# Softmax denominators inverted once per attention unit, with the Pool engine's probability work regrouped around the single reciprocal

A Trainium2 kernel in raw Bass, reviewed for correctness before it was run.

## The reference

~~~python
import numpy as np
import jax
import jax.numpy as jnp
def _softmax(x, axis=-1):
    return jax.nn.softmax(x, axis=axis)
def _gelu(x):
    return jax.nn.gelu(x, approximate=True)
def _silu(x):
    return jax.nn.silu(x)
def _sigmoid(x):
    return jax.nn.sigmoid(x)
def _layernorm(x, axis=-1, eps=1e-05):
    m = jnp.mean(x, axis=axis, keepdims=True)
    v = jnp.var(x, axis=axis, keepdims=True)
    return (x - m) / jnp.sqrt(v + eps)
def _scatter_add(tgt, idx, src, axis=0):
    return tgt.at[idx].add(src)
def _segment_sum(src, seg, n):
    return jax.ops.segment_sum(src, seg, n)
kernel_name = 'mk_xattn_ffn_d2_seqx_r4_1ad2f1'
def setup_inputs(seed: int=0):
    np.random.seed(seed)
    _w = jnp.asarray
    def _rec_inputs():
        import jax
        import jax.numpy as jnp
        _rk = jax.random.key(seed)
        x = 7.22e-05 + 1 * jax.random.normal(jax.random.fold_in(_rk, 1), (32, 256, 256), jnp.float32)
        _lenS = 256 - jax.random.randint(jax.random.fold_in(_rk, 7), (32,), 0, max(1, 256 // 4) + 1, jnp.int32)
        _lenS2 = 77 - jax.random.randint(jax.random.fold_in(_rk, 8), (32,), 0, max(1, 77 // 4) + 1, jnp.int32)
        _ctx_768P = jax.random.normal(jax.random.fold_in(_rk, 11), (32, 16, 192), jnp.float32)
        _ctx_768c = jax.random.dirichlet(jax.random.fold_in(_rk, 511), 0.3 * jnp.ones((16,), jnp.float32), (32, 77))
        _ctx_768t = jnp.einsum('bsk,bkd->bsd', _ctx_768c, _ctx_768P)
        _ctx_768t = _ctx_768t * jax.lax.rsqrt(jnp.mean(jnp.square(_ctx_768t)) + 1e-12) * 0.953939
        ctx_768 = 2.09791e-05 + 1.00001 * (_ctx_768t + 0.3 * jax.random.normal(jax.random.fold_in(_rk, 611), (32, 77, 192), jnp.float32))
        return (x, ctx_768)
    x, ctx_768 = _rec_inputs()
    def _L0_xattn_setup():
        import jax, jax.numpy as jnp
        import numpy as np
        HEADS = 16
        DIM_HEAD = 64
        key = jax.random.key(seed)
        ks = jax.random.split(key, 7)
        B, Nq, Dq = (4, 512, 256)
        Nk, Dc = (256, 192)
        inner = HEADS * DIM_HEAD
        sq = 1.0 / np.sqrt(Dq)
        sc = 1.0 / np.sqrt(Dc)
        si = 1.0 / np.sqrt(inner)
        return {'x': jax.random.normal(ks[0], (B, Nq, Dq), dtype=jnp.float32), 'context': jax.random.normal(ks[1], (B, Nk, Dc), dtype=jnp.float32), 'Wq': jax.random.normal(ks[2], (Dq, inner), dtype=jnp.float32) * sq, 'Wk': jax.random.normal(ks[3], (Dc, inner), dtype=jnp.float32) * sc, 'Wv': jax.random.normal(ks[4], (Dc, inner), dtype=jnp.float32) * sc, 'Wo': jax.random.normal(ks[5], (inner, Dq), dtype=jnp.float32) * si, 'bo': jax.random.normal(ks[6], (Dq,), dtype=jnp.float32) * 0.01}
    _L0_xattn_all = _L0_xattn_setup()
    _L0_xattn_in = {k: v for k, v in _L0_xattn_all.items() if k in ('Wq', 'Wk', 'Wv', 'Wo', 'bo')}
    del _L0_xattn_all
    def _L0_ffn_setup():
        import jax, jax.numpy as jnp
        import numpy as np
        DIM = 256
        HIDDEN = 768
        SCALE = 1.0 / 127.0
        def _dequant(w_int, dtype):
            return w_int.astype(dtype) * jnp.asarray(SCALE, dtype)
        key = jax.random.key(seed)
        k_x, k_g, k_u, k_d = jax.random.split(key, 4)
        x = jax.random.normal(k_x, (4, 512, DIM), dtype=jnp.float32)
        w_gate = jax.random.randint(k_g, (HIDDEN, DIM), -127, 128, dtype=jnp.int32)
        w_up = jax.random.randint(k_u, (HIDDEN, DIM), -127, 128, dtype=jnp.int32)
        w_down = jax.random.randint(k_d, (DIM, HIDDEN), -127, 128, dtype=jnp.int32)
        return {'x': x, 'w_gate': w_gate, 'w_up': w_up, 'w_down': w_down}
    _L0_ffn_all = _L0_ffn_setup()
    _L0_ffn_in = {k: v for k, v in _L0_ffn_all.items() if k in ('w_gate', 'w_up', 'w_down')}
    del _L0_ffn_all
    def _L1_xattn_setup():
        import jax, jax.numpy as jnp
        import numpy as np
        HEADS = 16
        DIM_HEAD = 64
        key = jax.random.key(seed)
        ks = jax.random.split(key, 7)
        b, n, m = (2, 512, 256)
        query_dim, context_dim = (256, 192)
        inner = HEADS * DIM_HEAD
        s_q = 1.0 / np.sqrt(query_dim)
        s_c = 1.0 / np.sqrt(context_dim)
        s_i = 1.0 / np.sqrt(inner)
        return {'x': jax.random.normal(ks[0], (b, n, query_dim), jnp.float32), 'context': jax.random.normal(ks[1], (b, m, context_dim), jnp.float32), 'Wq': jax.random.normal(ks[2], (query_dim, inner), jnp.float32) * s_q, 'Wk': jax.random.normal(ks[3], (context_dim, inner), jnp.float32) * s_c, 'Wv': jax.random.normal(ks[4], (context_dim, inner), jnp.float32) * s_c, 'Wo': jax.random.normal(ks[5], (inner, query_dim), jnp.float32) * s_i, 'bo': jax.random.normal(ks[6], (query_dim,), jnp.float32) * 0.01}
    _L1_xattn_all = _L1_xattn_setup()
    _L1_xattn_in = {k: v for k, v in _L1_xattn_all.items() if k in ('Wq', 'Wk', 'Wv', 'Wo', 'bo')}
    del _L1_xattn_all
    def _L1_ffn_setup():
        import jax, jax.numpy as jnp
        import numpy as np
        INT8_MAX = 127.0
        def _absmax_scale(x, axes):
            amax = jnp.max(jnp.abs(x), axis=axes, keepdims=True)
            return jnp.maximum(amax, 1e-12) / INT8_MAX
        key = jax.random.key(seed)
        k1, k2 = jax.random.split(key)
        lhs = jax.random.normal(k1, (4, 2048, 256), dtype=jnp.float32)
        rhs = jax.random.normal(k2, (256, 256), dtype=jnp.float32)
        return {'lhs': lhs, 'rhs': rhs}
    _L1_ffn_all = _L1_ffn_setup()
    _L1_ffn_in = {k: v for k, v in _L1_ffn_all.items() if k in ('rhs',)}
    del _L1_ffn_all
    return {'x': x, 'ctx_768': ctx_768, 'L0_xattn_Wq': _L0_xattn_in['Wq'], 'L0_xattn_Wk': _L0_xattn_in['Wk'], 'L0_xattn_Wv': _L0_xattn_in['Wv'], 'L0_xattn_Wo': _L0_xattn_in['Wo'], 'L0_xattn_bo': _L0_xattn_in['bo'], 'L0_ffn_w_gate': _L0_ffn_in['w_gate'], 'L0_ffn_w_up': _L0_ffn_in['w_up'], 'L0_ffn_w_down': _L0_ffn_in['w_down'], 'L1_xattn_Wq': _L1_xattn_in['Wq'], 'L1_xattn_Wk': _L1_xattn_in['Wk'], 'L1_xattn_Wv': _L1_xattn_in['Wv'], 'L1_xattn_Wo': _L1_xattn_in['Wo'], 'L1_xattn_bo': _L1_xattn_in['bo'], 'L1_ffn_rhs': _L1_ffn_in['rhs']}
def reference(x, ctx_768, L0_xattn_Wq, L0_xattn_Wk, L0_xattn_Wv, L0_xattn_Wo, L0_xattn_bo, L0_ffn_w_gate, L0_ffn_w_up, L0_ffn_w_down, L1_xattn_Wq, L1_xattn_Wk, L1_xattn_Wv, L1_xattn_Wo, L1_xattn_bo, L1_ffn_rhs):
    import jax
    import jax.numpy as jnp
    def _L0_xattn_ref(x, context, Wq, Wk, Wv, Wo, bo):
        import jax, jax.numpy as jnp
        import numpy as np
        HEADS = 16
        DIM_HEAD = 64
        B, Nq, _ = x.shape
        Nk = context.shape[1]
        h, dh = (HEADS, DIM_HEAD)
        q = (x @ Wq).reshape(B, Nq, h, dh)
        k = (context @ Wk).reshape(B, Nk, h, dh)
        v = (context @ Wv).reshape(B, Nk, h, dh)
        scale = 1.0 / jnp.sqrt(jnp.asarray(dh, dtype=x.dtype))
        scores = jnp.einsum('bqhd,bkhd->bhqk', q, k) * scale
        attn = jax.nn.softmax(scores, axis=-1)
        out = jnp.einsum('bhqk,bkhd->bqhd', attn, v).reshape(B, Nq, h * dh)
        return out @ Wo + bo
    def _L0_ffn_ref(x, w_gate, w_up, w_down):
        import jax, jax.numpy as jnp
        import numpy as np
        DIM = 256
        HIDDEN = 768
        SCALE = 1.0 / 127.0
        def _dequant(w_int, dtype):
            return w_int.astype(dtype) * jnp.asarray(SCALE, dtype)
        wg = _dequant(w_gate, x.dtype)
        wu = _dequant(w_up, x.dtype)
        wd = _dequant(w_down, x.dtype)
        gate = jnp.einsum('bsd,hd->bsh', x, wg)
        up = jnp.einsum('bsd,hd->bsh', x, wu)
        h = jax.nn.silu(gate) * up
        return jnp.einsum('bsh,dh->bsd', h, wd)
    def _L1_xattn_ref(x, context, Wq, Wk, Wv, Wo, bo):
        import jax, jax.numpy as jnp
        import numpy as np
        HEADS = 16
        DIM_HEAD = 64
        b, n, _ = x.shape
        h, d = (HEADS, DIM_HEAD)
        scale = d ** (-0.5)
        q = (x @ Wq).reshape(b, n, h, d).transpose(0, 2, 1, 3)
        k = (context @ Wk).reshape(b, -1, h, d).transpose(0, 2, 1, 3)
        v = (context @ Wv).reshape(b, -1, h, d).transpose(0, 2, 1, 3)
        sim = jnp.einsum('bhid,bhjd->bhij', q, k) * scale
        attn = jax.nn.softmax(sim, axis=-1)
        out = jnp.einsum('bhij,bhjd->bhid', attn, v)
        out = out.transpose(0, 2, 1, 3).reshape(b, n, h * d)
        return out @ Wo + bo
    def _L1_ffn_ref(lhs, rhs):
        import jax, jax.numpy as jnp
        import numpy as np
        INT8_MAX = 127.0
        def _absmax_scale(x, axes):
            amax = jnp.max(jnp.abs(x), axis=axes, keepdims=True)
            return jnp.maximum(amax, 1e-12) / INT8_MAX
        lhs_scale = _absmax_scale(lhs, (2,))
        rhs_scale = _absmax_scale(rhs, (0,))
        q_lhs = jnp.clip(jnp.round(lhs / lhs_scale), -INT8_MAX, INT8_MAX).astype(jnp.int8)
        q_rhs = jnp.clip(jnp.round(rhs / rhs_scale), -INT8_MAX, INT8_MAX).astype(jnp.int8)
        acc = jax.lax.dot_general(q_lhs, q_rhs, (((2,), (0,)), ((), ())), preferred_element_type=jnp.int32)
        return acc.astype(jnp.float32) * lhs_scale * rhs_scale
    x = x + _L0_xattn_ref(_layernorm(x, axis=-1), ctx_768, L0_xattn_Wq, L0_xattn_Wk, L0_xattn_Wv, L0_xattn_Wo, L0_xattn_bo)
    x = x + _L0_ffn_ref(_layernorm(x, axis=-1), L0_ffn_w_gate, L0_ffn_w_up, L0_ffn_w_down)
    x = x + _L1_xattn_ref(_layernorm(x, axis=-1), ctx_768, L1_xattn_Wq, L1_xattn_Wk, L1_xattn_Wv, L1_xattn_Wo, L1_xattn_bo)
    x = x + _L1_ffn_ref(_layernorm(x, axis=-1), L1_ffn_rhs)
    return x
_drawn_inputs = setup_inputs
def setup_inputs(seed=0):
    import zlib
    import numpy as np
    out = dict(_drawn_inputs(seed))
    spreads = {}
    factors = {'L0_xattn_bo': 4.286,
     'L1_xattn_Wq': 8.0,
     'L1_xattn_Wk': 8.0,
     'L1_xattn_Wv': 8.0,
     'L1_xattn_Wo': 8.0,
     'L1_xattn_bo': 8.0,
     'L1_ffn_rhs': 3.421}
    for name, (base, spread) in spreads.items():
        noise = np.random.default_rng([zlib.crc32(name.encode()), seed]).standard_normal(out[name].shape)
        drawn = base * np.exp(spread * noise) if base else spread * noise
        out[name] = jnp.asarray(drawn.astype(out[name].dtype))
    for name, factor in factors.items():
        out[name] = (out[name] * factor).astype(out[name].dtype)
    return out
~~~

## The kernel before

This version passed the check below.

Parts that the change does not touch are left out, as marked.

~~~python
from contextlib import ExitStack
import numpy as np
import concourse.bass as bass
from concourse import mybir
ALU = mybir.AluOpType
ACT = mybir.ActivationFunctionType
F32 = mybir.dt.float32
F32R = mybir.dt.float32r
F16 = mybir.dt.float16
I32 = mybir.dt.int32
AX_X = mybir.AxisListType.X
P = 128
HEADS, DH = 16, 64
UNITS = 4
HPU = HEADS // UNITS
PPU = HPU // 2
EPS = 1e-5
INT8_MAX = 127.0
MAGIC = 1.5 * 2.0 ** 23
def xattn_ffn_kernel(nc, x, ctx, wq0, wk0, wv0, wo0, bo0, w_gate, w_up, w_down,
                     wq1, wk1, wv1, wo1, bo1, rhs, out):
    B, NQ, D = x.shape
    NK, DC = ctx.shape[1], ctx.shape[2]
    INNER = HEADS * DH
    HID = w_gate.shape[0]
    QT = NQ // P
    KT = D // P
    MT = INNER // P
    HC = HID // P
    HALF = MT // 2
    DCR = DC - P
    TOK = B * NK
    HB = 4
    HG = HB * NK
    GRP = 2 * HG
    NG = TOK // GRP
    SUB = [(0, P), (P, P), (2 * P, HG - 2 * P)]
    VR = (GRP + P - 1) // P
    SUBV = [(t * P, min(P, GRP - t * P)) for t in range(VR)]
    assert NG * GRP == TOK and DCR == 64 and KT == 2 and QT == 2 and HC == 6
    NB = 2 * B
    G_SCALE = 0.5 / INT8_MAX
    W_UP = 64.0
    Q_DOWN, O_DOWN = DH ** -0.5 / W_UP, 1.0 / W_UP
    H_UP = 0.5
    HID_SCALE = 0.5 * H_UP / INT8_MAX ** 2
    FFN_SCALE = 1.0 / (H_UP * INT8_MAX)
    stack = ExitStack()
    with stack:
        def sb(name, shape, dt, where=stack):
            return where.enter_context(nc.sbuf_tensor(name, shape, dt))
        def sem(name):
            return stack.enter_context(nc.semaphore(name))
        keys_d = [nc.dram_tensor(f"keys_{l}", (P, B, 2, 2, HALF, NK), F16).ap() for l in range(2)]
        vals_d = [nc.dram_tensor(f"vals_{l}", (2, TOK, INNER), F16).ap() for l in range(2)]
        mid_d = nc.dram_tensor("mid_x", (B, NQ, D), F32).ap()
        nrm_d = nc.dram_tensor("mid_n", (B, NQ, D), F32).ap()
# ... lines 58 to 77 left out
        psum = stack.enter_context(nc.psum_tensor("psum", [P, 8, 512], F32))
# ... lines 79 to 85 left out
        SC = psum[:, 0:2, 0:HPU * NK]
        OV = psum[:, 4, :].rearrange("p (a q) -> p a q", q=NQ)
        OV_END = psum[:, 0, :].rearrange("p (a q) -> p a q", q=NQ)
        OA = psum[:, 5, :].rearrange("p (t d) -> p t d", d=D)
        RG = [psum[:, i, :].rearrange("p (a q) -> p a q", q=NQ) for i in (6, 7, 2, 3)]
        FIRST = psum[:, 0, :].rearrange("p (a q) -> p a q", q=NQ)
# ... lines 92 to 158 left out
        NQO, NT = len(qo_items), len(turned)
# ... lines 160 to 172 left out
        HALVES = INNER // 512
        KVL = 2 * MT + VR * HALVES
        KVT = 2 * KVL
        RING = 4
        assert KVT % RING == 0
        LATE_AT = ((0, 0), (0, 1), (0, 2), (0, 3), (1, 1), (1, 3), (2, 0), (2, 1))
        LATE = len(LATE_AT)
        LATE_BASE = NG * KVT - LATE
        LATE_T = VR - LATE // HALVES
# ... lines 182 to 216 left out
        STORE_LATE = {(0, 3): 1, (1, 1): 2, (2, 1): 3, (2, 3): 4}
# ... lines 218 to 300 left out
        CONVERT_AT = {(1, 16): 0, (1, 20): 1, (1, 42): 2, (1, 46): 3, (2, 16): 4, (2, 20): 5}
        QO_AT = {(0, 43): 0, (0, 47): 1, (1, 6): 2, (1, 24): 3, (1, 50): 4, (2, 6): 5, (2, 24): 6, (3, 41): 7}
        QO_LOW_AT = {(i, j + 1): k for (i, j), k in QO_AT.items()}
        WEIGHT_AT = {5: 2, 9: 3, 17: 4, 20: 5}
        INTS_FROM = (KVL + 18, KVL + 23, KVT + 18, KVT + 23, KVT + 43, KVT + 48)
        WEIGHTS_AFTER = {(1, 0, 2): 0, (1, 0, 3): 1, (1, 1, 4): 2, (2, 0, 0): 3, (2, 0, 3): 5}
        SPLIT_AT = {(0, 20): 0, (0, 23): 1, (1, 29): 0, (1, 33): 1, (2, 29): 0, (2, 33): 1}
        with nc.Block() as block:
# ... lines 309 to 402 left out
            def _(pool):
# ... lines 404 to 430 left out
                def load_qo(k):
                    if k >= 4:
                        pool.wait_ge(s_wl, k - 3)
                    elif k >= 2:
                        pool.wait_ge(s_kl, k + 3)
                    d, src = qo_raw[k], qo_items[k][0]
# ... lines 437 to 518 left out
            def _(dve):
# ... lines 520 to 566 left out
                def scales_of_rhs():
# ... lines 568 to 573 left out
                    dve.wait_ge(s_rq, 2)
                    dve.reciprocal(r_inv[:, :], r_scale[:, :]).then_inc(s_rq, 1)
                    dve.wait_ge(s_rq, 3)
                    dve.wait_ge(s_kp, 6)
# ... lines 578 to 646 left out
            def _(pe):
# ... lines 648 to 672 left out
                def tile_product(i, j, l, kind, a, b):
# ... lines 674 to 678 left out
                    if l == 0 and kind == "k" and a == 0:
                        if i == 0:
                            pe.wait_ge(s_cl, 2 * b + 2)
                        elif b == 0:
                            pe.wait_ge(s_ctd, 16 * i)
                    pe.wait_ge(s_kvf, i * KVT + j + 1)
# ... lines 685 to 749 left out
        ex = [sb(f"ex{i}", [P, QT, HPU, NK], F32) for i in range(2)]
        den = [sb(f"den{i}", [P, QT, HPU], F32) for i in range(2)]
        rden = [sb(f"rden{i}", [P, QT, HPU], F32) for i in range(2)]
        pr = sb("pr", [P, QT, HPU, NK], F32)
        pT = [sb(f"pT_{i}", [P, 2, 2 * HPU, P], F16) for i in range(UNITS)]
# ... lines 755 to 784 left out
        s_sgo = sem("s_sgo")
        s_s, s_m, s_e, s_r = sem("s_s"), sem("s_m"), sem("s_e"), sem("s_r")
        s_p, s_ph, s_pl = sem("s_p"), sem("s_ph"), sem("s_pl")
        s_pt = [sem(f"s_pt{i}") for i in range(UNITS)]
# ... lines 789 to 811 left out
        def weighed(like, u):
            return OV_END if (like, u) == (NB, UNITS - 1) else OV
        FAR = range(-3, 4)
        def layers(h):
            return {d: (h + d) // B if 0 <= h + d < NB else None for d in FAR}
        LOW_DVE = (1, 4)
        LOW_POOL = tuple(c for c in range(HC) if c not in LOW_DVE)
# ... lines 819 to 858 left out
        last_use = [(("q", 2), -1), (("q", 3), -1), (("turned_x", 0), -1), None]
        for h in range(NB + 2):
            lay = layers(h)
            plan = {}
# ... lines 863 to 872 left out
        LOOPS = ((4, B - 4), (B + 4, NB - 4))
# ... lines 874 to 876 left out
        def bodies(eng, body, steps=(2, 2)):
            done = 0
            for (first, last), step in zip(LOOPS, steps):
# ... lines 880 to 884 left out
                done = last
            for h in range(done, NB + 2):
                body(h, h, *kinds[h])
        with nc.Block() as block:
            @block.sync
            def _(sp):
# ... lines 891 to 922 left out
                def body(h, like, lay, plan):
# ... lines 924 to 937 left out
                    for u in range(UNITS):
# ... lines 939 to 982 left out
                        if (like, u) in STORE_LATE:
                            store_late_values(STORE_LATE[like, u])
                for h in range(NB + 2):
                    body(h, h, *kinds[h])
                store_output(B - 1)
# ... lines 988 to 991 left out
            def _(pe):
                def scores(k, u, k_need):
                    pe.wait_ge(s_ql, k + 1)
                    pe.wait_ge(s_kb[u // 2], k_need)
                    after(pe, s_e, 2 * k)
                    pe.sem_inc(s_sgo, 1)
                    i = u % 2
# ... lines 999 to 1024 left out
                def weigh_values(k, u, v_need, p_need, o):
# ... lines 1026 to 1028 left out
                    else:
                        pe.wait_ge(s_e, QT * UNITS * NB)
                    pe.wait_ge(s_pt[u], p_need)
                    for a in range(PPU):
# ... lines 1033 to 1071 left out
                def body(h, like, lay, plan):
# ... lines 1073 to 1078 left out
                    for u in range(UNITS):
# ... lines 1080 to 1111 left out
                        if u == 3 and lay[-2] == 0:
                            gate_up(3, bank("gu", 3))
                        if (like, u) == (NB, 2):
                            weigh_values(n + u - 3, (u - 3) % UNITS, 16 * (h + (u - 3) // UNITS + 1),
                                         32 * (h + (u - 3) // UNITS + 1), OV_END)
# ... lines 1117 to 1120 left out
                        if u == 2 and lay[-2] == 1:
                            pe.wait_ge(s_qi, h - 1 - B)
                            turn(pe, as_f16(bank("turned_q", 0)), q_i).then_inc(s_qt, 1)
                        if three is not None and (like, u) != (NB, 2):
                            weigh_values(n + u - 3, (u - 3) % UNITS, 16 * (h + (u - 3) // UNITS + 1),
                                         32 * (h + (u - 3) // UNITS + 1), OV)
# ... lines 1127 to 1137 left out
            def _(act):
                def body(h, like, lay, plan):
# ... lines 1140 to 1153 left out
                    def high_probabilities(v, t):
                        k = UNITS * (NB - 1) + v
                        act.wait_ge(s_p, QT * k + t + 1)
                        act.wait_ge(s_pt[(v - 2) % UNITS], 32 * (NB - 1 + v // 2))
                        high(act, p16[v % 2][:, t, 0, :, 0:NK], pr[:, t, :, :]).then_inc(s_ph, 1)
                    def exponentials(k, i, t):
                        act.wait_ge(s_m, QT * k + t + 1)
                        after(act, s_p, QT * (k - 2) + t + 1)
                        for b in range(HPU):
                            last = act.activation(ex[i][:, t, b, :], SC[:, t, b * NK:(b + 1) * NK], ACT.Exp,
                                                  bias=nmax[i][:, t, b:b + 1], accum_out=den[i][:, t, b:b + 1])
                        last.then_inc(s_e, 1)
                    for u in range(UNITS):
                        if u == 0 and lay[-3] == 0:
                            high_hidden(3, h - 3)
                        if u == 3 and lay[2] == 0:
                            cast_rows(act, h + 2)
                        if u == 2 and lay[-2] == 0:
                            tanh_gate(0, h - 2)
                        if u == 3 and lay[-2] == 0:
                            high_hidden(0, h - 2)
                        if u == 3 and lay[-2] == 0:
                            high_hidden(1, h - 2)
                        if lay[-1] is not None:
                            act.wait_ge(s_pv, n + u - 3)
                            high(act, oT_h[u % 2][:, :, :], weighed(like, u)).then_inc(s_oh, 1)
                        if (like, u) == (NB, 0):
                            high_probabilities(2, 1)
                            high_probabilities(3, 0)
                        if (like, u) == (NB, 1):
                            high_probabilities(3, 1)
                        if late_tile(like, u) is not None:
                            e = late_tile(like, u)
                            if e % HALVES == 0:
                                act.wait_ge(s_sv[LATE_T + e // HALVES], 16 * 2 * (2 * NG - 1))
                            act.wait_ge(s_kv, LATE_BASE + e + 1)
                            high(act, late_place(0, e), late_bank(e), O_DOWN).then_inc(s_kvh, 1)
                        if u == 2 and lay[-2] == 1 and like <= NB:
                            act.wait_ge(s_li, h - 1 - B)
                            after(act, s_qi, h - 2 - B)
                            for t in range(QT):
                                act.activation(q_a[:, t, :], x2[:, t, :], ACT.Copy, scale=linv[:, t:t + 1],
                                               bias=MAGIC).then_inc(s_qa, 1)
                        if u == 0 and lay[-3] == 0:
                            tanh_gate(4, h - 3)
                        if u == 1 and lay[-3] == 0:
                            high_hidden(4, h - 3)
                        if lay[(u + 1) // UNITS] is not None:
                            act.wait_ge(s_q, n + u + 2)
                            after(act, s_s, QT * (n + u))
                            high(act, qT_h[(u + 1) % 2][:, :, :], RG[(u + 1) % 2], Q_DOWN).then_inc(s_qh, 1)
                        if u == 1 and lay[-3] == 0:
                            tanh_gate(5, h - 3)
                        if lay[0] is not None:
                            exponentials(n + u, u % 2, 0)
                        if u == 1 and lay[1] == 1:
                            act.wait_ge(s_xt, h + 3 - B)
                            high(act, turned_rows(like + 1, 0),
                                 bank("turned_x", 0).rearrange("p k (t q) -> p t k q", q=P)).then_inc(s_xh, 1)
                        if u == 2 and lay[2] == 0:
                            act.wait_ge(s_nmr[0], h + 2)
                            act.wait_ge(s_x16l, h + 1)
                            normalise(act, xn, x_in, rs1, 0, s_xn)
                        if u == 3 and lay[-2] == 0:
                            tanh_gate(2, h - 2)
                        if u == 3 and lay[-3] == 0:
                            act.wait_ge(s_nmr[2], h - 2)
                            act.wait_ge(s_ys, 16 * (h - 2))
                            normalise(act, yn, y, rs3, 2, s_yn)
                        if u == 3 and lay[-2] == 0:
                            tanh_gate(3, h - 2)
                        if lay[0] is not None:
                            exponentials(n + u, u % 2, 1)
                        if u == 1 and lay[-3] == 0:
                            high_hidden(5, h - 3)
                        if u == 0 and lay[-2] == 0:
                            act.wait_ge(s_x2, QT * (h - 1))
                            after(act, s_x2d, 16 * (h - 2))
                            high(act, x216[:, :, 0, :], x2[:, :, :]).then_inc(s_x216h, 1)
                        if u == 2 and lay[-2] == 0:
                            tanh_gate(1, h - 2)
                        if u == 3 and lay[-2] == 0:
                            high_hidden(2, h - 2)
                bodies(act, body, (1, 2))
            @block.vector
            def _(dve):
                def body(h, like, lay, plan):
                    n = UNITS * h
                    def bank(*use):
                        return RG[plan[use][0]]
                    def sigmoid_gate(c, b):
                        dve.wait_ge(s_th, HC * b + c + 1)
                        dve.scalar_tensor_tensor(out=sg[:, c % 2, :], in0=th[:, c % 2, :], scalar=1.0,
                                                 in1=bank("gu", c)[:, 0, :], op0=ALU.add,
                                                 op1=ALU.mult).then_inc(s_sg, 1)
                    def hidden(c, b):
                        o = bank("gu", c)
                        dve.wait_ge(s_sg, HC * b + c + 1)
                        if c == 1:
                            after(dve, s_hlp, len(LOW_POOL) * b)
                        elif c >= 2 and c - 2 in LOW_POOL:
                            dve.wait_ge(s_hlp, len(LOW_POOL) * b + LOW_POOL.index(c - 2) + 1)
                        dve.scalar_tensor_tensor(out=hf[:, c % 2, :], in0=o[:, 1, :], scalar=HID_SCALE,
                                                 in1=sg[:, c % 2, :], op0=ALU.mult, op1=ALU.mult).then_inc(s_hf, 1)
                    def low_hidden(c, b):
                        dve.wait_ge(s_hh, HC * b + c + 1)
                        low(dve, hT_l[:, c, :], hf[:, c % 2, :], hT_h[:, c, :]).then_inc(s_hld, 1)
                    def out_rows(t):
                        dve.wait_ge(s_d, QT * (h - 3) + t + 1)
                        dve.wait_ge(s_yx, h - 2)
                        dve.scalar_tensor_tensor(out=y[:, t, :], in0=bank("down", t)[:, 0, :], scalar=FFN_SCALE,
                                                 in1=y[:, t, :], op0=ALU.mult, op1=ALU.add).then_inc(s_yd, 1)
                    def quantising_scale(g):
                        dve.wait_ge(s_am, g + 1)
                        dve.tensor_scalar(lsc[:, :], (am_n if like == NB + 1 else am)[:, :], 1e-12, 1.0 / INT8_MAX, ALU.max,
                                          ALU.mult).then_inc(s_ls, 1)
                        dve.wait_ge(s_ls, g + 1)
                        dve.reciprocal(linv[:, :], lsc[:, :]).then_inc(s_li, 1)
                    def maxima(k, i, t):
                        dve.wait_ge(s_s, QT * k + t + 1)
                        dve.tensor_reduce(nmax[i][:, t, :], SC[:, t, :].rearrange("p (h k) -> p h k", k=NK), AX_X,
                                          ALU.max, negate=True).then_inc(s_m, 1)
                    def reciprocals(k, i, t):
                        dve.wait_ge(s_e, QT * k + t + 1)
                        dve.reciprocal(rden[i][:, t, :], den[i][:, t, :]).then_inc(s_r, 1)
                    for u in range(UNITS):
                        if u == 0 and lay[-2] == 0:
                            dve.wait_ge(s_x1, h - 1)
                            spreads(dve, x1, st2, s_st2)
                        if u == 2 and lay[2] == 0:
                            dve.wait_ge(s_x, 16 * (h + 3))
                            spreads(dve, x_in, st1, s_st)
                        if u == 2 and lay[2] == 0:
                            moments(dve, 0, st1, mv1, ve1, s_st, s_mv, h + 2)
                        if u == 2 and lay[-2] == 0:
                            sigmoid_gate(0, h - 2)
                        if u == 3 and lay[-3] == 0:
                            moments(dve, 2, st3, mv3, ve3, s_st3, s_mv3, h - 3)
                        if u == 3 and lay[2] == 0:
                            low_rows(dve, h + 2)
                        if lay[(u - 1) // UNITS] is not None:
                            reciprocals(n + u - 1, (u - 1) % 2, 1)
                        if lay[0] is not None:
                            maxima(n + u, u % 2, 0)
                        if u == 0 and lay[-2] == 0:
                            moments(dve, 1, st2, mv2, ve2, s_st2, s_mv2, h - 2)
                        if u == 2 and lay[-2] == 0:
                            hidden(0, h - 2)
                        if u == 2 and lay[-3] == 0:
                            out_rows(0)
                        if u == 2 and lay[2] == 0:
                            shift(dve, 0, mv1, rs1, h + 2)
                        if lay[-1] is not None:
                            dve.wait_ge(s_oh, n + u - 3)
                            low(dve, oT_l[u % 2][:, :, :], weighed(like, u), oT_h[u % 2][:, :, :]).then_inc(s_ol, 1)
                        if u == 2 and lay[-2] == 1:
                            dve.wait_ge(s_qa, QT * (h - 1 - B))
                            after(dve, s_qt, h - 2 - B)
                            dve.tensor_scalar(q_i[:, :, :], q_a[:, :, :], MAGIC + INT8_MAX, MAGIC,
                                              ALU.min, ALU.subtract).then_inc(s_qi, 1)
                        if lay[0] is not None:
                            maxima(n + u, u % 2, 1)
                        if u == 0 and lay[-2] == 1:
                            dve.wait_ge(s_x1, h - 1)
                            spreads(dve, x1, st2, s_st2)
                            moments(dve, 1, st2, mv2, ve2, s_st2, s_mv2, h - 2)
                        if u == 0 and like == NB + 1:
                            for t in range(QT):
                                dve.tensor_scalar(x2[:, t, :], x1[:, t, :], mv2[:, t, 0:1], None,
                                                  ALU.subtract).then_inc(s_x2, 1)
                            dve.wait_ge(s_x2, QT * (h - 1))
                            dve.tensor_reduce(am[:, :], x2[:, :, :], AX_X, ALU.max,
                                              apply_absolute_value=True).then_inc(s_end, 1)
                            dve.wait_ge(s_end, 1)
                            dve.wait_ge(s_inv[1], h - 1)
                            dve.tensor_tensor(am_n[:, :], am[:, :], rs2[:, :], ALU.mult).then_inc(s_am, 1)
                            quantising_scale(h - 2 - B)
                            dve.wait_ge(s_li, h - 1 - B)
                            dve.tensor_tensor(step_n[:, :], linv[:, :], rs2[:, :], ALU.mult).then_inc(s_end, 1)
                            dve.wait_ge(s_end, 2)
                            for t in range(QT):
                                dve.tensor_scalar(q_a[:, t, :], x2[:, t, :], step_n[:, t:t + 1], MAGIC, ALU.mult,
                                                  ALU.add).then_inc(s_qa, 1)
                        if late_tile(like, u) is not None:
                            e = late_tile(like, u)
                            dve.wait_ge(s_kvh, LATE_BASE + e + 1)
                            dve.scalar_tensor_tensor(out=late_place(1, e), in0=late_bank(e), scalar=O_DOWN,
                                                     in1=late_place(0, e), op0=ALU.mult,
                                                     op1=ALU.subtract).then_inc(s_kvf, 1)
                        if u == 1 and lay[-3] == 0:
                            low_hidden(4, h - 3)
                        if u == 1 and lay[-3] == 0:
                            sigmoid_gate(5, h - 3)
                        if u == 3 and lay[-3] == 0:
                            shift(dve, 2, mv3, rs3, h - 2)
                        if u == 1 and lay[-3] == 0:
                            hidden(5, h - 3)
                        if u == 0 and lay[-2] == 0:
                            normalise_rows(dve, 1, x2, x1, mv2, rs2, h - 1, s_x2)
                        if u == 3 and lay[-2] == 0:
                            low_hidden(1, h - 2)
                        if u == 0 and lay[-3] == 0:
                            sigmoid_gate(4, h - 3)
                        if lay[(u + 1) // UNITS] is not None:
                            dve.wait_ge(s_qh, n + u + 2)
                            low_q(dve, (u + 1) % 2, RG[(u + 1) % 2]).then_inc(s_ql, 1)
                        if u == 3 and lay[-2] == 1:
                            for t in range(QT):
                                dve.wait_ge(s_a1, QT * (h - 2 - B) + t + 1)
                                dve.scalar_tensor_tensor(out=ya[:, t, :], in0=bank("quant", t)[:, 0, :],
                                                         scalar=lsc[:, t:t + 1], in1=rhs_sb[:, :], op0=ALU.mult,
                                                         op1=ALU.mult).then_inc(s_ya, 1)
                        if u == 1 and lay[-2] == 1 and like <= NB:
                            normalise_rows(dve, 1, x2, x1, mv2, rs2, h - 1, s_x2)
                        if u == 1 and lay[1] == 1:
                            dve.wait_ge(s_xh, h + 3 - B)
                            low(dve, turned_rows(like + 1, 1),
                                bank("turned_x", 0).rearrange("p k (t q) -> p t k q", q=P),
                                turned_rows(like + 1, 0)).then_inc(s_xl, 1)
                        if u == 1 and lay[-2] == 1 and like <= NB:
                            dve.wait_ge(s_x2, QT * (h - 1))
                            dve.tensor_reduce(am[:, :], x2[:, :, :], AX_X, ALU.max,
                                              apply_absolute_value=True).then_inc(s_am, 1)
                            quantising_scale(h - 2 - B)
                        if u == 2 and lay[-1] == 1:
                            dve.wait_ge(s_xr, 16 * h)
                            bias = bo_b[lay[-1]][:, :].unsqueeze(1).to_broadcast([P, QT, D])
                            dve.tensor_tensor(x_res[:, :, :], x_res[:, :, :], bias, ALU.add).then_inc(s_xb, 1)
                        if u == 2 and lay[-2] == 1:
                            dve.wait_ge(s_qt, h - 1 - B)
                            after(dve, s_a1, QT * (h - 2 - B))
                            dve.tensor_scalar(qiT[:, :, :], as_f16(bank("turned_q", 0)), -INT8_MAX, None,
                                              ALU.max).then_inc(s_qe, 1)
                        if u == 2 and lay[-3] == 0:
                            out_rows(1)
                        if u == 0 and lay[-3] == 0:
                            hidden(4, h - 3)
                        if u == 3 and lay[-2] == 0:
                            sigmoid_gate(2, h - 2)
                            hidden(2, h - 2)
                            sigmoid_gate(3, h - 2)
                            hidden(3, h - 2)
                        if lay[0] is not None:
                            reciprocals(n + u, u % 2, 0)
                        if u == 0 and lay[-2] == 0:
                            dve.wait_ge(s_x216h, h - 1)
                            low(dve, x216[:, :, 1, :], x2[:, :, :], x216[:, :, 0, :]).then_inc(s_x216l, 1)
                        if u == 3 and lay[-2] == 1:
                            dve.wait_ge(s_ya, QT * (h - 1 - B))
                            after(dve, s_yo, 16 * (h - 2 - B))
                            dve.tensor_tensor(yo[:, :, :], ya[:, :, :], x1[:, :, :], ALU.add).then_inc(s_ysum, 1)
                        if u == 2 and lay[-3] == 0:
                            dve.wait_ge(s_yd, QT * (h - 2))
                            spreads(dve, y, st3, s_st3)
                        if u == 2 and lay[-2] == 0:
                            sigmoid_gate(1, h - 2)
                        if u == 2 and lay[-2] == 0:
                            hidden(1, h - 2)
                        if u == 3 and lay[-1] is not None:
                            dve.wait_ge(s_oa, h)
                            dve.wait_ge(s_xb, h)
                            after(dve, s_x2, QT * (h - 1))
                            if lay[-2] == 1:
                                dve.wait_ge(s_ysum, h - 1 - B)
                            if lay[-1] == 0 or like == B + 1:
                                after(dve, s_yx, h - 1)
                            dve.scalar_tensor_tensor(out=x1[:, :, :], in0=OA, scalar=O_DOWN, in1=x_res[:, :, :],
                                                     op0=ALU.mult, op1=ALU.add).then_inc(s_x1, 1)
                bodies(dve, body, (1, 2))
            @block.gpsimd
            def _(pool):
                def body(h, like, lay, plan):
                    def low_hidden(c, b):
                        pool.wait_ge(s_hh, HC * b + c + 1)
                        pool.tensor_tensor(hT_l[:, c, :], hf[:, c % 2, :], hT_h[:, c, :],
                                           ALU.subtract).then_inc(s_hlp, 1)
                    def weights_of(b, v, t):
                        k = UNITS * b + v
                        i = v % 2
                        pool.wait_ge(s_r, QT * k + t + 1)
                        after(pool, s_pl, QT * (k - 1) + t + 1)
                        r = rden[i][:, t, :].unsqueeze(2).to_broadcast([P, HPU, NK])
                        pool.tensor_tensor(pr[:, t, :, :], ex[i][:, t, :, :], r, ALU.mult).then_inc(s_p, 1)
                    def low_of(b, v, t):
                        d = p16[v % 2]
                        pool.wait_ge(s_ph, QT * (UNITS * b + v) + t + 1)
                        pool.tensor_tensor(d[:, t, 1, :, 0:NK], pr[:, t, :, :], d[:, t, 0, :, 0:NK],
                                           ALU.subtract).then_inc(s_pl, 1)
                    def probabilities(b, v, t, between=None):
                        k = UNITS * b + v
                        weights_of(b, v, t)
                        pool.wait_ge(s_p, QT * k + t + 1)
                        after(pool, s_pt[(v - 2) % UNITS], 32 * (b + v // 2))
                        pool.tensor_copy(p16[v % 2][:, t, 0, :, 0:NK], pr[:, t, :, :]).then_inc(s_ph, 1)
                        if between is not None:
                            low_hidden(*between)
                        low_of(b, v, t)
                    for u in range(UNITS):
                        if u == 0 and lay[-3] == 0:
                            low_hidden(2, h - 3)
                        if u == 2 and lay[-1] == 0:
                            pool.wait_ge(s_xr, 16 * h)
                            bias = bo_b[lay[-1]][:, :].unsqueeze(1).to_broadcast([P, QT, D])
                            pool.tensor_tensor(x_res[:, :, :], x_res[:, :, :], bias, ALU.add).then_inc(s_xb, 1)
                        if (like, u) == (NB - 1, 3):
                            weights_of(h, 2, 1)
                        elif (like, u) == (NB, 0):
                            weights_of(h - 1, 3, 1)
                            low_of(h - 1, 3, 0)
                            low_of(h - 1, 3, 1)
                        elif lay[(u - 1) // UNITS] is not None:
                            probabilities(h + (u - 1) // UNITS, (u - 1) % UNITS, 1,
                                          (5, h - 3) if u == 1 and lay[-3] == 0 else None)
                        elif u == 1 and lay[-3] == 0:
                            low_hidden(5, h - 3)
                        if u == 0 and lay[-3] == 0:
                            low_hidden(3, h - 3)
                        if u == 3 and lay[-2] == 0:
                            after(pool, s_y, 16 * (h - 1))
                            after(pool, s_yn, QT * (h - 2))
                            pool.wait_ge(s_x1, h - 1)
                            pool.tensor_copy(y[:, :, :], x1[:, :, :]).then_inc(s_yx, 1)
                        if u == 1 and lay[2] == 0:
                            inverse(pool, 0, ve1, rs1, h + 2)
                        if (like, u) == (NB - 1, 3):
                            weights_of(h, 3, 0)
                            low_of(h, 2, 1)
                        elif lay[0] is not None:
                            probabilities(h, u, 0)
                        if u == 2 and lay[-3] == 0:
                            inverse(pool, 2, ve3, rs3, h - 2)
                        if u == 2 and lay[-2] == 0:
                            low_hidden(0, h - 2)
                        if u == 3 and lay[-1] is not None:
                            inverse(pool, 1, ve2, rs2, h)
                for h in range(NB + 2):
                    body(h, h, *kinds[h])
_INS = ['x', 'ctx_768', 'L0_xattn_Wq', 'L0_xattn_Wk', 'L0_xattn_Wv', 'L0_xattn_Wo', 'L0_xattn_bo',
        'L0_ffn_w_gate', 'L0_ffn_w_up', 'L0_ffn_w_down', 'L1_xattn_Wq', 'L1_xattn_Wk', 'L1_xattn_Wv',
        'L1_xattn_Wo', 'L1_xattn_bo', 'L1_ffn_rhs']
_OUTS = [((32, 256, 256), 'float32')]
def kernel(**inputs):
    import numpy as _np
    import concourse.bacc as _bacc
    from concourse import mybir as _mybir
    from concourse.bass_utils import run_bass_kernel_spmd as _run
    nc = _bacc.Bacc("TRN2", target_bir_lowering=False, num_devices=1)
    arrays, args = {}, []
    for name in _INS:
        a = _np.ascontiguousarray(inputs[name])
        arrays[f"in_{name}_dram"] = a
        args.append(nc.dram_tensor(f"in_{name}_dram", a.shape, _mybir.dt.from_np(a.dtype), kind="ExternalInput").ap())
    for i, (shape, dtype) in enumerate(_OUTS):
        dt = _mybir.dt.from_np(_np.dtype(dtype))
        args.append(nc.dram_tensor(f"out_{i}_dram", shape, dt, kind="ExternalOutput").ap())
    xattn_ffn_kernel(nc, *args)
    r = _run(nc, [arrays], core_ids=[0])
    return r.results[0]["out_0_dram"]
~~~

## The change

The change replaces two half-size Vector reciprocals per attention unit with one over the whole `[P, QT, HPU]` denominator tile, saving a fixed instruction cost per unit. Semaphore `s_r` now counts units instead of half-units. The Pool engine's work on query half 0 moves from its own unit to the next one, just ahead of half 1, because both halves now become available together. The hand-written drain of the last units, where ScalarE takes over the fp16 rounding, is re-ordered to match.

~~~diff
--- before.py
+++ after.py
@@ -1272,11 +1272,11 @@
                     def maxima(k, i, t):
                         dve.wait_ge(s_s, QT * k + t + 1)
                         dve.tensor_reduce(nmax[i][:, t, :], SC[:, t, :].rearrange("p (h k) -> p h k", k=NK), AX_X,
                                           ALU.max, negate=True).then_inc(s_m, 1)
-                    def reciprocals(k, i, t):
-                        dve.wait_ge(s_e, QT * k + t + 1)
-                        dve.reciprocal(rden[i][:, t, :], den[i][:, t, :]).then_inc(s_r, 1)
+                    def reciprocals(k, i):
+                        dve.wait_ge(s_e, QT * k + 2)
+                        dve.reciprocal(rden[i][:, :, :], den[i][:, :, :]).then_inc(s_r, 1)
                     for u in range(UNITS):
                         if u == 0 and lay[-2] == 0:
                             dve.wait_ge(s_x1, h - 1)
                             spreads(dve, x1, st2, s_st2)
@@ -1291,9 +1291,9 @@
                             moments(dve, 2, st3, mv3, ve3, s_st3, s_mv3, h - 3)
                         if u == 3 and lay[2] == 0:
                             low_rows(dve, h + 2)
                         if lay[(u - 1) // UNITS] is not None:
-                            reciprocals(n + u - 1, (u - 1) % 2, 1)
+                            reciprocals(n + u - 1, (u - 1) % 2)
                         if lay[0] is not None:
                             maxima(n + u, u % 2, 0)
                         if u == 0 and lay[-2] == 0:
                             moments(dve, 1, st2, mv2, ve2, s_st2, s_mv2, h - 2)
@@ -1392,10 +1392,8 @@
                             sigmoid_gate(2, h - 2)
                             hidden(2, h - 2)
                             sigmoid_gate(3, h - 2)
                             hidden(3, h - 2)
-                        if lay[0] is not None:
-                            reciprocals(n + u, u % 2, 0)
                         if u == 0 and lay[-2] == 0:
                             dve.wait_ge(s_x216h, h - 1)
                             low(dve, x216[:, :, 1, :], x2[:, :, :], x216[:, :, 0, :]).then_inc(s_x216l, 1)
                         if u == 3 and lay[-2] == 1:
@@ -1429,9 +1427,9 @@
                                            ALU.subtract).then_inc(s_hlp, 1)
                     def weights_of(b, v, t):
                         k = UNITS * b + v
                         i = v % 2
-                        pool.wait_ge(s_r, QT * k + t + 1)
+                        pool.wait_ge(s_r, k + 1)
                         after(pool, s_pl, QT * (k - 1) + t + 1)
                         r = rden[i][:, t, :].unsqueeze(2).to_broadcast([P, HPU, NK])
                         pool.tensor_tensor(pr[:, t, :, :], ex[i][:, t, :, :], r, ALU.mult).then_inc(s_p, 1)
                     def low_of(b, v, t):
@@ -1450,16 +1448,20 @@
                         low_of(b, v, t)
                     for u in range(UNITS):
                         if u == 0 and lay[-3] == 0:
                             low_hidden(2, h - 3)
+                        if lay[(u - 1) // UNITS] is not None and (like, u) != (NB, 0):
+                            probabilities(h + (u - 1) // UNITS, (u - 1) % UNITS, 0)
                         if u == 2 and lay[-1] == 0:
                             pool.wait_ge(s_xr, 16 * h)
                             bias = bo_b[lay[-1]][:, :].unsqueeze(1).to_broadcast([P, QT, D])
                             pool.tensor_tensor(x_res[:, :, :], x_res[:, :, :], bias, ALU.add).then_inc(s_xb, 1)
                         if (like, u) == (NB - 1, 3):
                             weights_of(h, 2, 1)
                         elif (like, u) == (NB, 0):
+                            weights_of(h - 1, 3, 0)
                             weights_of(h - 1, 3, 1)
+                            low_of(h - 1, 2, 1)
                             low_of(h - 1, 3, 0)
                             low_of(h - 1, 3, 1)
                         elif lay[(u - 1) // UNITS] is not None:
                             probabilities(h + (u - 1) // UNITS, (u - 1) % UNITS, 1,
@@ -1474,13 +1476,8 @@
                             pool.wait_ge(s_x1, h - 1)
                             pool.tensor_copy(y[:, :, :], x1[:, :, :]).then_inc(s_yx, 1)
                         if u == 1 and lay[2] == 0:
                             inverse(pool, 0, ve1, rs1, h + 2)
-                        if (like, u) == (NB - 1, 3):
-                            weights_of(h, 3, 0)
-                            low_of(h, 2, 1)
-                        elif lay[0] is not None:
-                            probabilities(h, u, 0)
                         if u == 2 and lay[-3] == 0:
                             inverse(pool, 2, ve3, rs3, h - 2)
                         if u == 2 and lay[-2] == 0:
                             low_hidden(0, h - 2)
~~~

## The check

The check is the build for the chip, then a run in the instruction-level simulator with its race detector on. The run must end, and the outputs must be finite and agree with the reference within bounds. The ways it can end:

A. it passes
B. a data race: two accesses to the same memory (SBUF, PSUM or DRAM) that nothing orders, a PSUM bank conflict among them
C. a semaphore race: a wait that different increments can meet, or an increment or clear that is not ordered with a wait and can change what the wait sees
D. deadlock or hang: instructions wait on each other for ever, whether the build finds the cycle, the simulator stops, or the run times out
E. NaN or inf turns up in an output or on the way
F. wrong values: finite, but they differ from the reference by more than the check allows
G. a read of memory that was never written or still holds another tile's data, or an access out of bounds
H. the build refuses the kernel: no space, an operand or instruction that the hardware rules do not allow, or a check of the builder such as low-precision accumulation
I. the chip stops the program with an error

## The review, before the run

Constants: B = 32, NB = 64, UNITS = 4, QT = 2. Units are numbered k = 0..255.

**`den` and `rden`.** The merged reciprocal waits `s_e >= QT * k + 2`, so both halves of `den[i]` have been written. ACT rewrites `den[i]` and `ex[i]` for k+2 only after `after(act, s_p, QT * (k - 2) + t + 1)`. That means a Pool multiply of the earlier unit is done, hence its reciprocal too. `rden[i]` is overwritten for k only after `s_e` shows exponentials(k, 1). Those waited for `s_p >= QT * (k - 2) + 2`, so both old readers have finished. Safe.

**`s_r`.** There is one increment per unit, and `weights_of` waits `k + 1`. The call guarded by `lay[(u - 1) // UNITS]` runs for every k from 0 through 255, the last at h = 64, u = 0. The counts agree.

**Steady state.** At unit K the Pool handles (K-1, 0) and then (K-1, 1). Both need the reciprocal of K-1, which DVE issues in unit K before `maxima(K, 0)`. ACT's exponentials(K) need `s_p` for K-2, which the Pool gave in unit K-1. There is no cycle in the visible code. `s_p`, `s_ph` and `s_pl` still rise in (k, t) order. SP's transpose order is not shown, so its tolerance of a later half 0 cannot be closed.

**`p16`.** The `s_pt` waits of k-2 are unchanged on both Pool and ACT. Safe.

**`pr`, a single buffer.** `weights_of(k, t)` overwrites `pr[:, t]` and is guarded by `after(pool, s_pl, QT * (k - 1) + t + 1)`. So `low_of(k - 1, t)` must already have run. In the ordinary path `probabilities` ends with `low_of`, so this holds. The hand-written drain deserves the least trust.

Old drain order on Pool: `weights_of(2,1)`, `weights_of(3,0)`, `low_of(2,1)`, then `weights_of(3,1)`, `low_of(3,0)`, `low_of(3,1)`. `low_of(2,1)` precedes `weights_of(3,1)`.

New order:
- At (NB-1, 3): `probabilities(h, 2, 0)`, then `weights_of(h, 2, 1)`.
- At (NB, 0): `weights_of(h - 1, 3, 0)`, `weights_of(h - 1, 3, 1)`, `low_of(h - 1, 2, 1)`, `low_of(h - 1, 3, 0)`, `low_of(h - 1, 3, 1)`.

Counting `s_pl`:
- Units 0..253 give 508.
- `low_of` of (254, 0), inside `probabilities(h, 2, 0)`, gives 509.
- `weights_of(63, 3, 0)` has k = 255 and needs 2·254 + 1 = 509, so it passes.
- `weights_of(63, 3, 1)` needs 2·254 + 2 = 510.

The 510th increment belongs to `low_of(63, 2, 1)`, which is the next statement in the same Pool stream. No other visible engine increments `s_pl`: the ACT and DVE bodies are shown whole, and ACT's `high_probabilities` raises only `s_ph`. The Trainium skill's page "PSUM — Partial Sum Buffer" describes the GpSimd queue as strict FIFO, so the Pool waits on itself for ever.

ACT cannot free it. `high_probabilities(2, 1)` and `(3, 0)` have their `s_p` values of 510 and 511. `high_probabilities(3, 1)` needs `s_p` 512, which never comes. The probabilities of the last two units are never completed, so their value products and the last output rows cannot follow.

The wait is also needed. `low_of(2,1)` still reads `pr[:, 1]` of unit 254, so dropping the guard would subtract against unit 255's data. The cure is to put `low_of(h - 1, 2, 1)` before `weights_of(h - 1, 3, 1)`.

**Other classes.** The reciprocal's shapes match and are fp32 in SBUF. Its operands are fully written before it runs. The arithmetic per element is unchanged. No new PSUM access appears.

Chances: A 2%, B 2%, C 1%, D 92%, E 0.5%, F 1%, G 0.5%, H 0.5%, I 0.5%.

Forecast: D.

## The result

The version deadlocked.

~~~text
DeadlockException: Deadlock detected!
simulate(): machine quiescent with 35 timeline(s) still parked — deadlock:
  core 0 I-13739: parked on DeviceAcquire { device: Engine { engine: PE, component: WAIT_STAGE }, role: OTHER, parts: DeviceParts { mask: 65535, mode: 0 } }
  core 0 I-13739: parked on SemWait { wait: SyncWait { sync_type: semaphore, id: 206, ant_name: Some("s_pt2"), wait_mode: sem_ge_imm, wait_value: Some(2048), wait_reg: None }, receive_overhead_ns: 29 }
  core 0 I-13740: parked on DeviceAcquire { device: Engine { engine: PE, component: WAIT_STAGE }, role: OTHER, parts: DeviceParts { mask: 65535, mode: 0 } }
  core 0 I-13741: parked on DeviceAcquire { device: Engine { engine: PE, component: WAIT_STAGE }, role: OTHER, parts: DeviceParts { mask: 65535, mode: 0 } }
  core 0 I-13742: parked on DeviceAcquire { device: Engine { engine: PE, component: WAIT_STAGE }, role: OTHER, parts: DeviceParts { mask: 65535, mode: 0 } }
  core 0 I-13743: parked on DeviceAcquire { device: Engine { engine: PE, component: WAIT_STAGE }, role: OTHER, parts: DeviceParts { mask: 65535, mode: 0 } }
  core 0 I-13744: parked on DeviceAcquire { device: Engine { engine: PE, component: WAIT_STAGE }, role: OTHER, parts: DeviceParts { mask: 65535, mode: 0 } }
  core 0 I-13745: parked on DeviceAcquire { device: Engine { engine: PE, component: WAIT_STAGE }, role: OTHER, parts: DeviceParts { mask: 65535, mode: 0 } }
  core 0 I-13746: parked on DeviceAcquire { device: Engine { engine: PE, component: WAIT_STAGE }, role: OTHER, parts: DeviceParts { mask: 65535, mode: 0 } }
  core 0 I-15829: parked on SemWait { wait: SyncWait { sync_type: semaphore, id: 201, ant_name: Some("s_p"), wait_mode: sem_ge_imm, wait_value: Some(512), wait_reg: None }, receive_overhead_ns: 4 }
  core 0 I-17918: parked on SemWait { wait: SyncWait { sync_type: semaphore, id: 209, ant_name: Some("s_oh"), wait_mode: sem_ge_imm, wait_value: Some(255), wait_reg: None }, receive_overhead_ns: 7 }
  core 0 I-17920: parked on DeviceAcquire { device: Engine { engine: DVE, component: WAIT_STAGE }, role: OTHER, parts: DeviceParts { mask: 65535, mode: 0 } }
  core 0 I-22752: parked on SemWait { wait: SyncWait { sync_type: semaphore, id: 203, ant
~~~

## The repair

A later version passed the same check. Against the failing version:

~~~diff
--- before.py
+++ after.py
@@ -1453,20 +1453,20 @@
                             probabilities(h + (u - 1) // UNITS, (u - 1) % UNITS, 0)
                         if u == 2 and lay[-1] == 0:
                             pool.wait_ge(s_xr, 16 * h)
                             bias = bo_b[lay[-1]][:, :].unsqueeze(1).to_broadcast([P, QT, D])
                             pool.tensor_tensor(x_res[:, :, :], x_res[:, :, :], bias, ALU.add).then_inc(s_xb, 1)
                         if (like, u) == (NB - 1, 3):
                             weights_of(h, 2, 1)
                         elif (like, u) == (NB, 0):
                             weights_of(h - 1, 3, 0)
+                            low_of(h - 1, 2, 1)
                             weights_of(h - 1, 3, 1)
-                            low_of(h - 1, 2, 1)
                             low_of(h - 1, 3, 0)
                             low_of(h - 1, 3, 1)
                         elif lay[(u - 1) // UNITS] is not None:
                             probabilities(h + (u - 1) // UNITS, (u - 1) % UNITS, 1,
                                           (5, h - 3) if u == 1 and lay[-3] == 0 else None)
                         elif u == 1 and lay[-3] == 0:
                             low_hidden(5, h - 3)
                         if u == 0 and lay[-3] == 0:
                             low_hidden(3, h - 3)
~~~

## Why

The fault is the statement order of the Pool engine's drain at `(like, u) == (NB, 0)`:

- `weights_of(h - 1, 3, 0)`
- `weights_of(h - 1, 3, 1)`
- `low_of(h - 1, 2, 1)`
- `low_of(h - 1, 3, 0)`
- `low_of(h - 1, 3, 1)`

`pr` has one slot per query half, so `weights_of` protects it with `after(pool, s_pl, QT * (k - 1) + t + 1)`. Each `low_of` raises `s_pl` by one. With B = 32, NB = 64, UNITS = 4 and QT = 2, the last unit is k = 255.

Units 0 to 253 raise `s_pl` to 508. At (63, 3), `probabilities(h, 2, 0)` runs its `low_of` and makes it 509, and `weights_of(h, 2, 1)` then fills `pr[:, 1]` for unit 254. At (64, 0), `weights_of(h - 1, 3, 0)` needs 2·254 + 1 = 509 and passes, making `s_p` 511. `weights_of(h - 1, 3, 1)` needs 2·254 + 2 = 510.

In code order the waiter, `weights_of(h - 1, 3, 1)`, stands first. The statement that should give increment 510, `low_of(h - 1, 2, 1)`, stands directly after it in the same Pool stream. The Pool therefore waits for a statement it has not reached.

The parked waits in the message follow from this.

- `s_p` at 512: ACT's `high_probabilities(3, 1)` at (64, 1) waits for 2·255 + 1 + 1 = 512. The blocked multiply would have supplied it.
- `s_pt2` at 2048: PE's `weigh_values` at (64, 1) is for unit (1 - 3) % 4 = 2 of h = 63, with a need of 32·(64 - 1 + 1) = 2048. Those are the transposed probabilities of unit 254, whose low half for t = 1 is the `low_of` never reached.
- `s_oh` at 255: DVE waits for n + u - 3 = 255 at (64, 2). ACT would raise it at (64, 2), but is held at (64, 1) by the wait on 512.

The last printed line breaks off at semaphore id 203. `s_p` is 201 and `s_pt2` is 206, and `s_ph`, `s_pl`, `s_pt0` and `s_pt1` are declared between them, so 203 fits `s_pl`. Its wait value and engine are cut off.

The repair only moves `low_of(h - 1, 2, 1)` ahead of `weights_of(h - 1, 3, 1)`. That `low_of` waits for `s_ph` at 510. ACT gives it in `high_probabilities(2, 1)`, which needs `s_p` 510, already given at (63, 3). `s_pl` then reaches 510 and the second multiply passes.

This cures the fault: the guard stays, and unit 254's data in `pr[:, 1]` is read before unit 255 overwrites it. The version before the change kept the same relation. There, `low_of(h, 2, 1)` stood in the (NB - 1, 3) branch, before `weights_of(h - 1, 3, 1)` in the (NB, 0) branch.

The merged reciprocal, the new `s_r` count and the moved `probabilities` call are unchanged by the repair, and the repaired version passed. On their own they did not cause the deadlock.

The evidence does not show the body of `after`, the sync engine's transposes or the remaining parked timelines. They do not affect the arithmetic above, provided `after` waits for at least the value it is given.

## On a chip

The fault would hang a chip too: the Pool's instruction stream would hold a semaphore wait that only a later instruction of the same stream could satisfy. This rests on the code's order. The Trainium skill's page "Debugging Trainium Hangs" names an unsatisfiable set of semaphore waits as a cause of kernel hangs; no chip run is shown.

## The review in hindsight

The review chose D and found the exact pair of statements. The deciding step was counting `s_pl` through the hand-written drain: 508 from units 0 to 253, 509 from `low_of` of (254, 0), and a wait for 510 whose increment "is the next statement in the same Pool stream". It then checked that ACT's `high_probabilities` raises only `s_ph`, and found no other source in the printed code.

Its prediction that `high_probabilities(3, 1)` would stay at `s_p` 512 is printed in the tool's message. Its cure is the repair that passed.

It also argued that the guard was needed because `pr[:, 1]` still held unit 254's data, so it did not mistake the wait for a superfluous one. Dropping the guard was not run.

It left one place open, the sync engine's transpose order when half 0 arrives later. The code for that is left out above. The repaired version keeps the later half 0 and passes, which closes it for this check. One supporting statement was too strong: ACT's body is not shown whole, since lines 1140 to 1153 of it are left out. The run ended as forecast all the same.

## What to carry to other kernels

When work is regrouped across trips, recount the hand-written prologue and drain separately from the steady state. Here the ordinary path kept each `low_of` before the next overwrite and only the drain broke it. For each reuse guard on a single buffer, find the statement that gives the exact awaited increment; if it is on the same engine, it must come earlier in the order in which that engine executes its stream. The cure here was to reorder, keeping the guard, because it protects data that is still to be read.
